# A change to a kernel

A Trainium2 kernel in Tile for eight cores. Each change is traced through the code before it is run; then its result is given, and at the end why.

## The inputs

From the reference program:

~~~python
kernel_name = 'mk_prb_d2_jaxref_r8_a4b85e'
~~~

The reference program's inputs, by name, type and shape, before any split over the cores:

~~~text
L0_attn_x: bfloat16 [32, 256, 128]
L0_attn_Wq: bfloat16 [128, 128]
L0_attn_Wk: bfloat16 [128, 128]
L0_attn_Wv: bfloat16 [128, 128]
L0_attn_Wo: bfloat16 [128, 128]
L0_attn_bo: bfloat16 [128]
L0_ffn_W_qkv: bfloat16 [128, 384]
L0_ffn_b_qkv: bfloat16 [384]
L0_ffn_W_gate: bfloat16 [128, 8]
L0_ffn_b_gate: bfloat16 [8]
L0_ffn_W_experts: bfloat16 [8, 128, 128]
L0_ffn_b_experts: bfloat16 [8, 128]
L1_attn_w_qkv: bfloat16 [384, 128]
L1_attn_w_out: bfloat16 [128, 128]
L1_ffn_w_gate: bfloat16 [352, 128]
L1_ffn_w_up: bfloat16 [352, 128]
L1_ffn_w_down: bfloat16 [128, 352]
~~~

## The kernel

This version passes the check below.

~~~python
import numpy as np
from concourse import mybir
import concourse.bass as bass
from concourse.masks import make_identity
F32 = mybir.dt.float32
F16 = mybir.dt.float16
BF = mybir.dt.bfloat16
I32 = mybir.dt.int32
A = mybir.AluOpType
AF = mybir.ActivationFunctionType
AX = mybir.AxisListType
HA, HK, HB, HG, HD = 8.30552932, 1.00422505, -0.36296846, 0.32713824, -1.89198251
FS = 2.0 ** 15
LN_FS = float(np.log(FS))
FMAX = float(FS * (1 - np.arccos(0.999) / np.pi) ** 16)
FMIN = float(FS * (1 - np.arccos(-0.999) / np.pi) ** 16)
GUARD = 1e-5
SLIM = 9.0
W8 = ("core_a", "core_b", "hbm")
def input_shard_spec():
    return {"L0_attn_x": (W8, None, None)}
def kernel(tc, ins, outs):
    nc = tc.nc
    V, S, P, T, SY = nc.vector, nc.scalar, nc.gpsimd, nc.tensor, nc.sync
    out = outs[0]
    from contextlib import ExitStack
    with ExitStack() as st:
        cst = st.enter_context(tc.tile_pool(name="cst", bufs=1))
        wk = st.enter_context(tc.tile_pool(name="wk", bufs=2))
        sc = st.enter_context(tc.tile_pool(name="sc", bufs=2, space=bass.MemoryType.PSUM))
        pop = st.enter_context(tc.tile_pool(name="pop", bufs=2, space=bass.MemoryType.PSUM))
        ms = st.enter_context(tc.tile_pool(name="ms", bufs=2, space=bass.MemoryType.PSUM))
        def ctile(shape, dt, name):
            return cst.tile(shape, dt, name=name)
        def SCT():
            return sc.tile([128, 1024], F32, name="sct")
        def MST(dt=F32):
            return ms.tile([128, 512 if dt == F32 else 1024], dt, name="mst")
        x = ctile([128, 4, 2, 128], BF, "x")
        xin = ins["L0_attn_x"]
        wqkv = ctile([128, 384], BF, "wqkv")
        wsq = ctile([128, 4, 128], BF, "wsq")
        bq = ctile([128, 2], BF, "bq")
        brow = ctile([1, 128 + 8 + 128], BF, "brow")
        wgate = ctile([128, 8], BF, "wgate")
        wexp = ctile([128, 8, 128], BF, "wexp")
        bexp = ctile([8, 128], BF, "bexp")
        w1 = ctile([128, 3, 128], BF, "w1")
        w1o = ctile([128, 128], BF, "w1o")
        wf = ctile([128, 1120], BF, "wf")
        V.memset(wf[:], 0.0)
        SY.dma_start(out=x[:, 0], in_=xin[0].rearrange("(p t) d -> p t d", t=2))
        S.dma_start(out=wqkv[:], in_=ins["L0_ffn_W_qkv"][:, :])
        S.dma_start(out=bq[:], in_=ins["L0_ffn_b_qkv"][0:256].rearrange("(a p) -> p a", p=128))
        SY.dma_start(out=x[:, 1], in_=xin[1].rearrange("(p t) d -> p t d", t=2))
        SY.dma_start(out=brow[:, 0:128], in_=ins["L0_ffn_b_qkv"][256:384].rearrange("(o n) -> o n", o=1))
        for i, n in enumerate(("L0_attn_Wq", "L0_attn_Wk", "L0_attn_Wv", "L0_attn_Wo")):
            (S, SY)[i % 2].dma_start(out=wsq[:, i], in_=ins[n][:, :])
        for b in (2, 3):
            SY.dma_start(out=x[:, b], in_=xin[b].rearrange("(p t) d -> p t d", t=2))
        SY.dma_start(out=wgate[:], in_=ins["L0_ffn_W_gate"][:, :])
        SY.dma_start(out=brow[:, 128:136], in_=ins["L0_ffn_b_gate"][:].rearrange("(o n) -> o n", o=1))
        SY.dma_start(out=brow[:, 136:264], in_=ins["L0_attn_bo"][:].rearrange("(o n) -> o n", o=1))
        SY.dma_start(out=wexp[:], in_=ins["L0_ffn_W_experts"][:, :, :].rearrange("e d f -> d e f"))
        SY.dma_start(out=bexp[:], in_=ins["L0_ffn_b_experts"][:, :])
        SY.dma_start(out=w1[:], in_=ins["L1_attn_w_qkv"][:, :].rearrange("(a p) d -> p a d", p=128))
        SY.dma_start(out=w1o[:], in_=ins["L1_attn_w_out"][:, :])
        for i, n in enumerate(("L1_ffn_w_gate", "L1_ffn_w_up")):
            SY.dma_start(out=wf[:, 384 * i:384 * i + 256].rearrange("p (a d) -> p a d", a=2),
                         in_=ins[n][0:256, :].rearrange("(a p) d -> p a d", p=128))
            SY.dma_start(out=wf[0:96, 384 * i + 256:384 * i + 384], in_=ins[n][256:352, :])
        SY.dma_start(out=wf[:, 768:1120], in_=ins["L1_ffn_w_down"][:, :])
        ET = mybir.EngineType
        LE = "natural_log_exp_and_others"
        order = st.enter_context(ExitStack())
        order.enter_context(tc.manual_schedule(engines={ET.Activation, ET.DVE}))
        S.preload_act_table_set(LE)
        idf = ctile([128, 128], F32, "idf")
        make_identity(nc, idf[:])
        id16 = ctile([128, 128], F16, "id16")
        V.tensor_copy(id16[:], idf[:])
        idb = ctile([128, 128], BF, "idb")
        V.tensor_copy(idb[:], idf[:])
        eps5 = ctile([128, 1], F32, "eps5")
        V.memset(eps5[:], 1e-5)
        tiny = ctile([128, 1], F32, "tiny")
        V.memset(tiny[:], 1e-12)
        idL = ctile([128, 128], F16, "idL")
        V.tensor_scalar(idL[:], idf[:], HA / HB, None, A.mult)
        idU = ctile([128, 128], F16, "idU")
        V.tensor_scalar(idU[:], idf[:], HD / HB, None, A.mult)
        one16 = ctile([16, 128], BF, "one16")
        V.memset(one16[:], 1.0)
        nhalf = ctile([128, 2], F32, "nhalf")
        P.memset(nhalf[:], -0.5)
        mk = ctile([128, 4], F32, "mk")
        V.tensor_reduce(mk[:], idf[:].rearrange("p (g j d) -> p j g d", g=4, j=4), AX.XY, A.add)
        ones = ctile([1, 128], F16, "ones")
        V.memset(ones[:], 1.0)
        wT = ctile([128, 4, 128], BF, "wT")
        pt = MST(BF)
        for i in range(4):
            T.transpose(pt[:, 128 * i:128 * i + 128], wsq[:, i], idb[:])
        V.tensor_copy(wT[:], pt[:, 0:512])
        wvv = ctile([128, 256], BF, "wvv")
        V.tensor_copy(wvv[:, 0:128], wT[:, 2])
        V.tensor_copy(wvv[:, 128:256], wqkv[:, 256:384])
        def ln_stats(src, tagp):
            n = len(src)
            bs = wk.tile([128, n, 6], F32, name="bs" + tagp)
            mv = wk.tile([128, n, 2], F32, name="mv" + tagp)
            for i in range(n):
                V.bn_stats(bs[:, i], src[i])
            for i in range(n):
                V.bn_aggr(mv[:, i], bs[:, i])
            return mv
        sqb = ctile([128, 1], F32, "sqb")
        V.memset(sqb[:], 0.5 + GUARD)
        hkb = ctile([128, 1], F32, "hkb")
        V.memset(hkb[:], HK)
        hgb = ctile([128, 1], F32, "hgb")
        V.memset(hgb[:], HG + LN_FS)
        xnT = ctile([128, 8, 128], F16, "xnT")
        xnL = ctile([128, 8, 128], F16, "xnL")
        qk = ctile([128, 4, 1024], F16, "qk")
        qhi = ctile([128, 4, 4, 256], F16, "qhi")
        qlo = ctile([128, 4, 4, 256], F16, "qlo")
        ks = ctile([128, 4, 256], F16, "ks")
        qs = ctile([128, 4, 4, 256], F16, "qs")
        vv = ctile([128, 8, 2, 16, 9], F16, "vv")
        P.memset(vv[:, :, :, :, 8:9], 1.0)
        bqs = ctile([128, 2], F32, "bqs")
        V.tensor_copy(bqs[:], bq[:])
        V.tensor_scalar(bqs[:, 0:1], bqs[:, 0:1], float(8 ** -0.5), None, A.mult)
        hs = ctile([128, 16], BF, "hs")
        hsf = ctile([128, 16], F32, "hsf")
        V.tensor_reduce(hsf[:], idf[:].rearrange("p (h d) -> p h d", d=8), AX.X, A.add)
        V.tensor_copy(hs[:], hsf[:])
        qkm = ctile([16, 4, 2], F32, "qkm")
        def pA(b):
            xs = [x[:, b, 0], x[:, b, 1]]
            mv = ln_stats(xs, "a")
            rs = wk.tile([128, 2], F32, name="rsa")
            S.activation(rs[:], mv[:, :, 1], AF.Ln, bias=eps5[:], scale=1.0)
            S.activation(rs[:], rs[:], AF.Exp, scale=-0.5)
            xh = wk.tile([128, 2, 2, 128], F16, name="xh", tag="C")
            for i in range(2):
                V.tensor_scalar(xh[:, 0, i], xs[i], mv[:, i, 0:1], rs[:, i:i + 1], A.subtract, A.mult)
            xf = wk.tile([128, 2, 128], F32, name="xf", tag="D")
            for i in range(2):
                V.tensor_scalar(xf[:, i], xs[i], mv[:, i, 0:1], rs[:, i:i + 1], A.subtract, A.mult)
            V.tensor_tensor(xh[:, 1], xf[:], xh[:, 0], A.subtract)
            for hl, dst in ((0, xnT), (1, xnL)):
                pt = MST(F16)
                for i in range(2):
                    T.transpose(pt[:, 128 * i:][:, 0:128], xh[:, hl, i], id16[:])
                V.tensor_copy(dst[:, 2 * b:2 * b + 2].rearrange("p i t -> p (i t)"), pt[:, 0:256])
        def pB(b):
            pq = MST()
            rhs = xnT[:, 2 * b:2 * b + 2].rearrange("p t d -> p (t d)")
            T.matmul(pq[:, 0:256], wqkv[:, 0:128], rhs, start=True, stop=True)
            T.matmul(pq[:, 256:512], wqkv[:, 128:256], rhs, start=True, stop=True)
            qe = wk.tile([128, 256], F16, name="qe")
            V.tensor_scalar(qe[:], pq[:, 0:256], float(8 ** -0.5), bqs[:, 0:1], A.mult, A.add)
            for j in range(4):
                V.tensor_scalar(qs[:, j, b], qe[:], mk[:, j:j + 1], None, A.mult)
            V.tensor_scalar(ks[:, b], pq[:, 256:512], bqs[:, 1:2], None, A.add)
            pv_ = MST()
            for t in range(2):
                T.matmul(pv_[:, 256 * t:256 * t + 256], xnT[:, 2 * b + t], wvv[:], start=True, stop=False)
                T.matmul(pv_[:, 256 * t + 128:256 * t + 256], ones[:], brow[:, 0:128], start=False, stop=True)
            V.tensor_copy(vv[:, 2 * b:2 * b + 2, :, :, 0:8].rearrange("p t a h d -> p (t a) h d"), pv_[:].rearrange("p (ta h d) -> p ta h d", h=16, d=8))
            sq2 = wk.tile([128, 2, 256], BF, name="sq2", tag="E")
            P.tensor_tensor(sq2[:, 0], qe[:], qe[:], A.mult)
            P.tensor_tensor(sq2[:, 1], ks[:, b], ks[:, b], A.mult)
            pn = MST()
            T.matmul(pn[0:16, :], hs[:], sq2[:].rearrange("p a t -> p (a t)"), start=True, stop=True)
            V.tensor_reduce(qkm[:, b], pn[0:16, :].rearrange("p (a t) -> p a t", a=2), AX.X, A.max)
        pqs, h16s = {}, {}
        def pCa(b):
            pq = MST()
            for t in range(2):
                T.matmul(pq[:, 256 * t:256 * t + 256], xnT[:, 2 * b + t], wT[:, 0:2].rearrange("p a d -> p (a d)"), start=True, stop=False)
                T.matmul(pq[:, 256 * t:256 * t + 256], xnL[:, 2 * b + t], wT[:, 0:2].rearrange("p a d -> p (a d)"), start=False, stop=True)
            sq = wk.tile([128, 512], F32, name="sq", tag="A")
            S.activation(sq[:], pq[:], AF.Square)
            n2 = wk.tile([128, 64], F32, name="n2")
            V.tensor_reduce(n2[:], sq[:].rearrange("p (h d) -> p h d", d=8), AX.X, A.add)
            V.tensor_scalar(n2[:], n2[:], 1e-12, None, A.max)
            pqs[b] = (pq, n2)
        def pCb(b):
            pq, n2 = pqs[b]
            S.activation(n2[:], n2[:], AF.Ln)
            S.activation(n2[:], n2[:], AF.Exp, scale=-0.5)
            qh = wk.tile([128, 64, 8], F32, name="qh", tag="B")
            V.tensor_tensor(qh[:], pq[:].rearrange("p (h d) -> p h d", d=8), n2[:].unsqueeze(2).broadcast_to([128, 64, 8]), A.mult)
            h16 = wk.tile([128, 2, 512], F16, name="h16", tag="C")
            qf = qh[:].rearrange("p h d -> p (h d)")
            V.tensor_copy(h16[:, 0], qf)
            V.tensor_tensor(h16[:, 1], qf, h16[:, 0], A.subtract)
            pt = MST(F16)
            for hl in range(2):
                for a in range(2):
                    for t in range(2):
                        T.transpose(pt[:, 128 * (4 * hl + 2 * a + t):][:, 0:128], h16[:, hl, 256 * t + 128 * a:256 * t + 128 * a + 128], id16[:])
            h16s[b] = pt
        def pCc(b):
            S.copy(qk[:, b], h16s[b][:])
            for j in range(4):
                V.tensor_scalar(qhi[:, j, b], qk[:, b, 0:256], mk[:, j:j + 1], None, A.mult)
                V.tensor_scalar(qlo[:, j, b], qk[:, b, 512:768], mk[:, j:j + 1], None, A.mult)
        pA(0)
        pB(0)
        pA(1)
        u = ctile([128, 2, 8, 1024], F32, "u")
        heads = [(g0 + e, j) for j in range(4) for g0 in (0, 2) for e in range(2)]
        def cscore(pst, ui, b, full):
            for kt in range(2):
                kk = slice(256 + 128 * kt, 256 + 128 * kt + 128)
                kl = slice(768 + 128 * kt, 768 + 128 * kt + 128)
                for term in range(3 if full else 1):
                    for e in range(2):
                        g, j = heads[2 * ui + e]
                        r = slice(32 * g, 32 * g + 32)
                        T.matmul(pst[:, 512 * e + 256 * kt:][:, 0:256], qk[r, b, kl if term == 1 else kk],
                                 (qlo if term == 2 else qhi)[r, j, b],
                                 start=full and term == 0, stop=(term == 2) if full else kt == 1, tile_position=(32 * g, 0))
        def sqrt_pass(b):
            for ui in range(8):
                pst = SCT()
                cscore(pst, ui, b, True)
                S.activation(u[:, b % 2, ui], pst[:], AF.Sqrt, bias=sqb[:], scale=-0.5)
        res = ctile([128, 4, 2, 128], BF, "res")
        epsd = float(1e-6 * FS)
        sc128 = float(128 ** -0.5)
        x1s = ctile([128, 2, 2, 128], F32, "x1s")
        xTs = ctile([128, 2, 512], F16, "xTs")
        tvs = ctile([128, 2, 512], F16, "tvs")
        pTs = ctile([128, 2, 512], F16, "pTs")
        os16 = ctile([128, 8, 128], F16, "os16")
        def pv(po, b, a, ui, Pt):
            for e in range(2):
                g, j = heads[2 * ui + e]
                h = 4 * g + j
                for t in range(2):
                    for kt in range(2):
                        T.matmul(po[:, t, h], Pt[:, 512 * e + 256 * kt + 128 * t:][:, 0:128], vv[:, 2 * b + kt, a, h],
                                 start=(kt == 0), stop=(kt == 1))
        def soft(b, hooks={}):
            po = pop.tile([128, 2, 16, 9], F32, name="po")
            for ui in range(8):
                pst = SCT()
                for kt in range(2):
                    for e in range(2):
                        g, j = heads[2 * ui + e]
                        r = slice(32 * g, 32 * g + 32)
                        T.matmul(pst[:, 512 * e + 256 * kt:][:, 0:256], ks[r, b, 128 * kt:128 * kt + 128], qs[r, j, b],
                                 start=True, stop=True, tile_position=(32 * g, 0))
                p4 = wk.tile([128, 1024], F16, name="p4", tag="B")
                S.activation(p4[:], pst[:], AF.Exp)
                pv(po, b, 1, ui, p4)
                for f in hooks.get(ui, ()):
                    f()
            rd = wk.tile([128, 2, 16], F32, name="rds")
            V.reciprocal(rd[:], po[:, :, :, 8])
            for t in range(2):
                V.tensor_tensor(os16[:, 2 * b + t].rearrange("p (h d) -> p h d", d=8), po[:, t, :, 0:8], rd[:, t].unsqueeze(2).broadcast_to([128, 16, 8]), A.mult)
        def cexp(po, b, ui, ul):
            u16, L = ul
            pst = SCT()
            for e in range(2):
                es = slice(512 * e, 512 * e + 512)
                T.matmul(pst[:, es], idU[:], u16[:, es], start=True, stop=False)
                T.matmul(pst[:, es], idL[:], L[:, es], start=False, stop=False)
            cscore(pst, ui, b, False)
            p4 = wk.tile([128, 1024], F16, name="p4", tag="B")
            S.activation(p4[:], pst[:], AF.Exp, bias=hgb[:], scale=HB)
            V.tensor_scalar(p4[:], p4[:], FMIN, FMAX, A.max, A.min)
            pv(po, b, 0, ui, p4)
        def cos(b, hooks={}):
            po = pop.tile([128, 2, 16, 9], F32, name="po")
            prev = []
            for ui in range(8):
                uu = u[:, b % 2, ui]
                u16 = wk.tile([128, 1024], F16, name="u16")
                P.tensor_copy(u16[:], uu)
                L = wk.tile([128, 1024], F16, name="L", tag="A")
                S.activation(L[:], uu, AF.Ln, bias=hkb[:], scale=-1.0)
                if prev:
                    cexp(po, b, ui - 1, prev)
                prev = (u16, L)
                for f in hooks.get(ui, ()):
                    f()
            cexp(po, b, 7, prev)
            return po
        def fix(b):
            for t in range(2):
                V.copy_predicated(os16[:, 2 * b + t], flag[:].broadcast_to([128, 128]), oslow[:, 2 * b + t])
        def l1a(b, po):
            x1 = x1s[:, b % 2]
            for t in range(2):
                i = 2 * b + t
                rd = wk.tile([128, 16], F32, name="rd")
                V.tensor_scalar(rd[:], po[:, t, :, 8], epsd, None, A.add)
                V.reciprocal(rd[:], rd[:])
                oc = wk.tile([128, 16, 8], F16, name="oc")
                V.tensor_tensor(oc[:], po[:, t, :, 0:8], rd[:].unsqueeze(2).broadcast_to([128, 16, 8]), A.mult)
                pt = MST(F16)
                T.transpose(pt[:, 0:128], oc[:].rearrange("p h d -> p (h d)"), id16[:])
                oT = wk.tile([128, 128], F16, name="oT")
                V.tensor_copy(oT[:], pt[:, 0:128])
                px = MST()
                T.matmul(px[:, 0:128], oT[:], wT[:, 3], start=True, stop=False)
                T.matmul(px[:, 0:128], ones[:], brow[:, 136:264], start=False, stop=False)
                T.matmul(px[:, 0:128], cT[:, i], bexp[:], start=False, stop=False)
                T.matmul(px[:, 0:128], idb[:], x[:, b, t], start=False, stop=False)
                T.matmul(px[:, 0:128], id16[:], os16[:, i], start=False, stop=False)
                for e in range(8):
                    T.matmul(px[:, 0:128], id16[:], ysc[:, i, e], start=False, stop=(e == 7))
                V.tensor_copy(x1[:, t], px[:, 0:128])
            mv = ln_stats([x1[:, 0], x1[:, 1]], "b")
            rs = wk.tile([128, 2], F32, name="rsb")
            P.tensor_scalar(rs[:], mv[:, :, 1], 1e-5, None, A.add)
            P.tensor_tensor(rs[:], rs[:], nhalf[:, 0:2], A.pow)
            x2 = wk.tile([128, 2, 128], F32, name="x2", tag="D")
            x216 = wk.tile([128, 2, 128], F16, name="x216")
            for t in range(2):
                V.tensor_scalar(x2[:, t], x1[:, t], mv[:, t, 0:1], rs[:, t:t + 1], A.subtract, A.mult)
            V.tensor_copy(x216[:], x2[:])
            xq = wk.tile([128, 2, 128], F16, name="xq")
            quant(x2[:].rearrange("p t (n s) -> p (t n) s", s=16), xq[:].rearrange("p t (n s) -> p (t n) s", s=16), 16, "x", V)
            pt = MST(F16)
            for t in range(2):
                T.transpose(pt[:, 128 * t:128 * t + 128], x216[:, t], id16[:])
                T.transpose(pt[:, 256 + 128 * t:256 + 128 * t + 128], xq[:, t], id16[:])
            xT = xTs[:, b % 2]
            V.tensor_copy(xT, pt[:, 0:512])
            pa = MST()
            T.matmul(pa[:, 0:256], Gm[:], xT[:, 0:256], start=True, stop=True)
            for t in range(2):
                T.matmul(pa[:, 256 + 128 * t:256 + 128 * t + 128], xT[:, 128 * t:128 * t + 128], Wvo[:], start=True, stop=True)
            tv = tvs[:, b % 2]
            V.tensor_copy(tv, pa[:])
            pS = MST()
            for t in range(2):
                T.matmul(pS[:, 256 * t:256 * t + 256], tv[:, 128 * t:128 * t + 128], xT[:, 0:256], start=True, stop=False)
                T.matmul(pS[:, 256 * t:256 * t + 256], idb[:], cm[:, t], start=False, stop=True)
            nm = wk.tile([128, 2], F32, name="nm")
            V.tensor_reduce(nm[:], pS[:].rearrange("p (t k) -> p t k", t=2), AX.X, A.max)
            V.tensor_scalar(nm[:], nm[:], -sc128, None, A.mult)
            pSs[b] = (pS, nm)
        pSs = {}
        def l1b(b):
            pS, nm = pSs[b]
            rsum = wk.tile([128, 2], F32, name="rsum")
            pr = wk.tile([128, 2, 256], F16, name="pr", tag="C")
            for t in range(2):
                S.activation(pr[:, t], pS[:, 256 * t:256 * t + 256], AF.Exp, bias=nm[:, t:t + 1], scale=sc128, accum_out=rsum[:, t:t + 1])
            V.reciprocal(rsum[:], rsum[:])
            dg = wk.tile([128, 2, 128], F16, name="dg")
            for t in range(2):
                V.tensor_scalar(dg[:, t], id16[:], rsum[:, t:t + 1], None, A.mult)
            pp = MST()
            for t in range(2):
                for kt in range(2):
                    T.matmul(pp[:, 256 * t + 128 * kt:][:, 0:128], pr[:, t, 128 * kt:128 * kt + 128], dg[:, t], start=True, stop=True)
            V.tensor_copy(pTs[:, b % 2], pp[:])
        gus = {}
        hhs = ctile([128, 2, 2, 352], F32, "hhs")
        def f1(b):
            xT = xTs[:, b % 2]
            for t in range(2):
                pst = SCT()
                T.matmul(pst[:, 0:352], xT[:, 256 + 128 * t:256 + 128 * t + 128], wgu[:, 0], start=True, stop=True)
                T.matmul(pst[:, 512:864], xT[:, 256 + 128 * t:256 + 128 * t + 128], wgu[:, 1], start=True, stop=True)
                hh = hhs[:, b % 2, t]
                S.activation(hh, pst[:, 0:352], AF.Tanh, scale=0.5)
                V.scalar_tensor_tensor(hh, hh, 1.0, pst[:, 0:352], A.add, A.mult)
                V.tensor_tensor(hh, hh, pst[:, 512:864], A.mult)
        def f2(b):
            tv, pT, x1 = tvs[:, b % 2], pTs[:, b % 2], x1s[:, b % 2]
            for t in range(2):
                hh = hhs[:, b % 2, t]
                hq = wk.tile([128, 352], F16, name="hq")
                quant(hh.rearrange("p (n s) -> p n s", s=16), hq[:].rearrange("p (n s) -> p n s", s=16), 22, "h", V if b == 3 and t == 0 else P)
                pt = MST(F16)
                for a in range(3):
                    n = 128 if a < 2 else 96
                    T.transpose(pt[0:n, 128 * a:128 * a + 128], hq[:, 128 * a:128 * a + n], id16[:])
                hT = wk.tile([128, 3, 128], F16, name="hT")
                V.tensor_copy(hT[:, 0:2], pt[:, 0:256].rearrange("p (a t) -> p a t", a=2))
                V.tensor_copy(hT[0:96, 2], pt[0:96, 256:384])
                pf = MST()
                for kt in range(2):
                    T.matmul(pf[:, 0:128], pT[:, 256 * t + 128 * kt:][:, 0:128], tv[:, 256 + 128 * kt:256 + 128 * kt + 128], start=(kt == 0), stop=False)
                for a in range(3):
                    n = 128 if a < 2 else 96
                    T.matmul(pf[:, 0:128], hT[0:n, a], wdn[0:n, a], start=False, stop=(a == 2))
                V.tensor_tensor(res[:, b, t], pf[:, 0:128], x1[:, t], A.add)
        order.close()
        order.enter_context(tc.manual_schedule(engines={ET.Activation}))
        soft(0, {0: [lambda: pCa(0)], 1: [lambda: pB(1)], 2: [lambda: pCb(0)], 3: [lambda: pA(2)], 5: [lambda: pCc(0)]})
        soft(1, {0: [lambda: pCa(1)], 1: [lambda: pB(2)], 2: [lambda: pCb(1)], 3: [lambda: pA(3)], 5: [lambda: pCc(1)]})
        soft(2, {0: [lambda: pCa(2)], 1: [lambda: pB(3)], 2: [lambda: pCb(2)], 5: [lambda: pCc(2)]})
        soft(3, {0: [lambda: pCa(3)], 2: [lambda: pCb(3)], 5: [lambda: pCc(3)]})
        pg = MST()
        lg = ctile([128, 8, 8], F32, "lg")
        for i in range(8):
            T.matmul(pg[:, 8 * i:8 * i + 8], xnT[:, i], wgate[:], start=True, stop=False)
            T.matmul(pg[:, 8 * i:8 * i + 8], xnL[:, i], wgate[:], start=False, stop=False)
            T.matmul(pg[:, 8 * i:8 * i + 8], ones[:], brow[:, 128:136], start=False, stop=True)
        V.tensor_copy(lg[:].rearrange("p i e -> p (i e)"), pg[:, 0:64])
        m8 = ctile([128, 8, 8], F32, "m8")
        rp = ctile([128, 8, 8], F32, "rp")
        for i in range(8):
            V.max(m8[:, i], lg[:, i])
        ex = ctile([128, 8, 8], F32, "ex")
        V.tensor_tensor(ex[:], lg[:], m8[:, :, 0:1].broadcast_to([128, 8, 8]), A.subtract)
        S.activation(ex[:], ex[:], AF.Exp)
        gs = ctile([128, 8], F32, "gs")
        V.tensor_reduce(gs[:], ex[:], AX.X, A.add)
        V.reciprocal(gs[:], gs[:])
        ix = ctile([128, 8, 8], mybir.dt.uint32, "ix")
        for i in range(8):
            V.max_index(ix[:, i], m8[:, i], lg[:, i])
        ixf = ctile([128, 8, 8], F32, "ixf")
        V.tensor_copy(ixf[:], ix[:])
        io = ctile([128, 8], F32, "io")
        P.iota(io[:], pattern=[[1, 8]], base=0, channel_multiplier=0, allow_small_or_imprecise_dtypes=True)
        rp2 = ctile([128, 8, 8], F32, "rp2")
        iob = io[:].unsqueeze(1).broadcast_to([128, 8, 8])
        V.tensor_tensor(rp[:], ixf[:, :, 0:1].broadcast_to([128, 8, 8]), iob, A.is_equal)
        V.tensor_tensor(rp2[:], ixf[:, :, 1:2].broadcast_to([128, 8, 8]), iob, A.is_equal)
        V.tensor_tensor(rp[:], rp[:], rp2[:], A.add)
        V.tensor_tensor(ex[:], ex[:], rp[:], A.mult)
        cb = ctile([128, 8, 8], F32, "cb")
        V.tensor_tensor(cb[:], ex[:], gs[:].unsqueeze(2).broadcast_to([128, 8, 8]), A.mult)
        cb16 = ctile([128, 8, 8], F16, "cb16")
        V.tensor_copy(cb16[:], cb[:])
        cT = ctile([8, 8, 128], F16, "cT")
        pt = MST(F16)
        for i in range(8):
            T.transpose(pt[0:8, 128 * i:128 * i + 128], cb16[:, i], id16[:])
        V.tensor_copy(cT[:].rearrange("p i t -> p (i t)"), pt[0:8, :])
        flag = ctile([128, 1], I32, "flag")
        vi = ctile([16, 2], F32, "vi")
        V.tensor_reduce(vi[:], qkm[:].rearrange("p b a -> p a b"), AX.X, A.max)
        V.tensor_tensor(vi[:, 0:1], vi[:, 0:1], vi[:, 1:2], A.mult)
        vb = ctile([16, 1], BF, "vb")
        V.tensor_scalar(vb[:], vi[:, 0:1], SLIM ** 2, None, A.is_gt)
        pn = MST()
        T.matmul(pn[:, 0:1], one16[:], vb[:], start=True, stop=True)
        V.tensor_copy(flag[:], pn[:, 0:1])
        oslow = ctile([128, 8, 128], F16, "oslow")
        P.memset(oslow[:], 0.0)
        fv = nc.values_load(flag[0:1, 0:1], engines={ET.PE, ET.Activation, ET.DVE}, min_val=0, max_val=16)
        sqrt_pass(0)
        def quant(src, dst, n, tg, E, tie=None):
            am = wk.tile([128, n], F32, name="am" + tg)
            V.tensor_reduce(am[:], src, AX.X, A.max, apply_absolute_value=True)
            sl = wk.tile([128, n], F32, name="sl" + tg)
            V.tensor_scalar(sl[:], am[:], 1.0 / 6.0, 1e-12, A.mult, A.max)
            iv = wk.tile([128, n], F32, name="iv" + tg)
            V.reciprocal(iv[:], sl[:])
            if tie is not None:
                V.tensor_scalar(iv[:], iv[:], tie, None, A.mult)
            y = wk.tile([128, n, 16], F32, name="y" + tg)
            E.tensor_tensor(y[:], src, iv[:].unsqueeze(2).broadcast_to([128, n, 16]), A.mult)
            cc = wk.tile([128, n, 16], F32, name="cc" + tg)
            V.tensor_scalar(cc[:].bitcast(I32), y[:].bitcast(I32), 0x7F800000, None, A.bitwise_and)
            V.tensor_scalar(cc[:], cc[:], 1.0, 1.5 * 2.0 ** 22, A.max, A.mult)
            E.tensor_tensor(y[:], y[:], cc[:], A.add)
            E.tensor_tensor(y[:], y[:], cc[:], A.subtract)
            E.tensor_tensor(dst, y[:], sl[:].unsqueeze(2).broadcast_to([128, n, 16]), A.mult)
        cm = ctile([128, 2, 256], BF, "cm")
        P.memset(cm[:], 0.0)
        for t in range(2):
            P.affine_select(out=cm[:, t].rearrange("p (s k) -> p s k", s=2), in_=cm[:, t].rearrange("p (s k) -> p s k", s=2),
                            compare_op=A.is_ge, fill=-1e30, base=t, pattern=[[-1, 2], [-2, 128]], channel_multiplier=2)
        wfq = ctile([128, 1120], F16, "wfq")
        for c0, n in ((0, 24), (384, 24), (768, 22)):
            quant(wf[:, c0:c0 + 16 * n].rearrange("p (n s) -> p n s", s=16), wfq[:, c0:c0 + 16 * n].rearrange("p (n s) -> p n s", s=16), n, "h", P, tie=1.0 - 2.0 ** -20)
        wgu = ctile([128, 2, 352], F16, "wgu")
        for i in range(2):
            pt = MST(F16)
            for a in range(3):
                n = 128 if a < 2 else 96
                T.transpose(pt[:, 128 * a:128 * a + n], wfq[0:n, 384 * i + 128 * a:384 * i + 128 * a + 128], id16[0:n, 0:n])
            V.tensor_scalar(wgu[:, i], pt[:, 0:352], (1.0, 0.5)[i], None, A.mult)
        wdn = ctile([128, 3, 128], F16, "wdn")
        pt = MST(F16)
        for a in range(3):
            n = 128 if a < 2 else 96
            T.transpose(pt[0:n, 128 * a:128 * a + 128], wfq[:, 768 + 128 * a:768 + 128 * a + n], id16[:])
        V.tensor_copy(wdn[:, 0:2], pt[:, 0:256])
        V.tensor_copy(wdn[0:96, 2], pt[0:96, 256:384])
        Gm = ctile([128, 128], F16, "Gm")
        Wvo = ctile([128, 128], F16, "Wvo")
        w1oT = ctile([128, 128], BF, "w1oT")
        pt = MST(BF)
        T.transpose(pt[:, 0:128], w1o[:], idb[:])
        V.tensor_copy(w1oT[:], pt[:, 0:128])
        pt = MST()
        T.matmul(pt[:, 0:128], w1[:, 0], w1[:, 1], start=True, stop=True)
        T.matmul(pt[:, 128:256], w1[:, 2], w1oT[:], start=True, stop=True)
        V.tensor_copy(Gm[:], pt[:, 0:128])
        V.tensor_copy(Wvo[:], pt[:, 128:256])
        sqrt_pass(1)
        ysc = cst.tile([128, 8, 8, 128], F16, name="ysc", tag="big")
        for i in range(8):
            pst = SCT()
            for h in range(2):
                T.matmul(pst[:, 512 * h:512 * h + 512], xnT[:, i], wexp[:, 4 * h:4 * h + 4].rearrange("p e f -> p (e f)"), start=True, stop=True)
            V.tensor_tensor(ysc[:, i], pst[:].rearrange("p (e f) -> p e f", e=8), cb[:, i].unsqueeze(2).broadcast_to([128, 8, 128]), A.mult)
        with tc.If(fv > 0):
            for i in range(8):
                b, t = i // 2, i % 2
                for g in range(4):
                    r = slice(32 * g, 32 * g + 32)
                    pst = SCT()
                    for j in range(4):
                        T.matmul(pst[:, 256 * j:256 * j + 256], qs[r, j, b, 128 * t:128 * t + 128], ks[r, b], start=True, stop=True, tile_position=(32 * g, 0))
                    nm4 = wk.tile([128, 4], F32, name="nm4")
                    V.tensor_reduce(nm4[:], pst[:].rearrange("p (j k) -> p j k", j=4), AX.X, A.max)
                    V.tensor_scalar(nm4[:], nm4[:], -1.0, None, A.mult)
                    pe_ = wk.tile([128, 1024], F16, name="pe_", tag="B")
                    for j in range(4):
                        S.activation(pe_[:, 256 * j:256 * j + 256], pst[:, 256 * j:256 * j + 256], AF.Exp, bias=nm4[:, j:j + 1])
                    pt = MST(F16)
                    for c in range(8):
                        T.transpose(pt[:, 128 * c:128 * c + 128], pe_[:, 128 * c:128 * c + 128], id16[:])
                    pTt = wk.tile([128, 1024], F16, name="pTt", tag="A")
                    V.tensor_copy(pTt[:], pt[:])
                    pf = MST()
                    for j in range(4):
                        for kt in range(2):
                            T.matmul(pf[:, 9 * j:9 * j + 9], pTt[:, 256 * j + 128 * kt:][:, 0:128], vv[:, 2 * b + kt, 1, 4 * g + j], start=kt == 0, stop=kt == 1)
                    o4 = wk.tile([128, 4, 9], F32, name="o4")
                    V.tensor_copy(o4[:].rearrange("p j d -> p (j d)"), pf[:, 0:36])
                    r4 = wk.tile([128, 4], F32, name="r4")
                    V.reciprocal(r4[:], o4[:, :, 8])
                    V.tensor_tensor(oslow[:, i, 32 * g:32 * g + 32].rearrange("p (j d) -> p j d", j=4), o4[:, :, 0:8], r4[:].unsqueeze(2).broadcast_to([128, 4, 8]), A.mult)
        S.preload_act_table_set(LE)
        po = cos(0)
        fix(0)
        l1a(0, po)
        po = cos(1, {7: [lambda: l1b(0)]})
        fix(1)
        l1a(1, po)
        fix(2)
        fix(3)
        sqrt_pass(2)
        sqrt_pass(3)
        S.preload_act_table_set("exp_and_others")
        l1b(1)
        f1(0)
        f1(1)
        f2(0)
        f2(1)
        S.preload_act_table_set(LE)
        po = cos(2)
        l1a(2, po)
        po = cos(3, {7: [lambda: l1b(2)]})
        l1a(3, po)
        S.preload_act_table_set("exp_and_others")
        f1(2)
        f2(2)
        l1b(3)
        f1(3)
        f2(3)
        order.close()
        every = cst.tile([128, 4, 8, 256], BF, name="every", tag="big")
        with tc.collective(replica_groups=[list(range(8))], shared_outs=[every[:, b] for b in range(4)], sems=4) as cc:
            for b in range(4):
                cc.remote_dma_broadcast_einops(every[:, b], res[:, b].rearrange("p t d -> p (t d)"), remote_sem=cc.sems[b], repeat="R p f -> S p R f")
                cc.wait_inc(cc.sems[b], 16, acquire=[every[:, b]])
        for b in range(4):
            SY.dma_start(out=out[:, :, :].rearrange("(r b) (p t) d -> p b r (t d)", b=4, t=2)[:, b], in_=every[:, b])
~~~

## The check

Each version is built for the chip and then run in the instruction-level simulator with its race detector on. The run must end, and the outputs must be finite and agree with the reference within bounds. A version can fail by a data race, a semaphore race, a deadlock, NaN or inf, wrong values, a read of memory that it has not written, or a refusal by the build. The simulator fills memory that was never written with NaN and refuses most reads of bytes that still belong to an earlier tile. Tile gives a tile its slot at its first write; tiles of one tag take their slots in the order in which the code first writes them, while other ready work may be reordered; a deadlock over slots is found when the kernel is built.

## Change 1, to the kernel above

~~~diff
--- before.py
+++ after.py
@@ -122,9 +122,8 @@
         V.memset(hgb[:], HG + LN_FS)
         xnT = ctile([128, 8, 128], F16, "xnT")
         xnL = ctile([128, 8, 128], F16, "xnL")
-        qk = ctile([128, 4, 1024], F16, "qk")
-        qhi = ctile([128, 4, 4, 256], F16, "qhi")
-        qlo = ctile([128, 4, 4, 256], F16, "qlo")
+        kst = ctile([96, 2, 4, 256], F16, "kst")
+        qst = ctile([96, 4, 2, 4, 256], F16, "qst")
         ks = ctile([128, 4, 256], F16, "ks")
         qs = ctile([128, 4, 4, 256], F16, "qs")
         vv = ctile([128, 8, 2, 16, 9], F16, "vv")
@@ -194,42 +193,44 @@
             S.activation(n2[:], n2[:], AF.Exp, scale=-0.5)
             qh = wk.tile([128, 64, 8], F32, name="qh", tag="B")
             V.tensor_tensor(qh[:], pq[:].rearrange("p (h d) -> p h d", d=8), n2[:].unsqueeze(2).broadcast_to([128, 64, 8]), A.mult)
-            h16 = wk.tile([128, 2, 512], F16, name="h16", tag="C")
-            qf = qh[:].rearrange("p h d -> p (h d)")
-            V.tensor_copy(h16[:, 0], qf)
-            V.tensor_tensor(h16[:, 1], qf, h16[:, 0], A.subtract)
-            pt = MST(F16)
-            for hl in range(2):
-                for a in range(2):
+            h16 = wk.tile([128, 2, 2, 4, 3, 32], F16, name="h16", tag="C")
+            qf = qh[:].rearrange("p (t a g h) d -> p t a g (h d)", t=2, a=2, g=4)
+            for a in range(2):
+                for t in range(2):
+                    V.tensor_copy(h16[:, t, a, :, 0], qf[:, t, a])
+                    P.tensor_copy(h16[:, t, a, :, 2 - a], h16[:, t, a, :, 0])
+                    V.tensor_tensor(h16[:, t, a, :, 1 + a], qf[:, t, a], h16[:, t, a, :, 0], A.subtract)
+            h16s[b] = []
+            for a in range(2):
+                pt = MST(F16)
+                for g in range(4):
                     for t in range(2):
-                        T.transpose(pt[:, 128 * (4 * hl + 2 * a + t):][:, 0:128], h16[:, hl, 256 * t + 128 * a:256 * t + 128 * a + 128], id16[:])
-            h16s[b] = pt
+                        T.transpose(pt[0:96, 256 * g + 128 * t:][:, 0:128], h16[:, t, a, g].rearrange("p c r -> p (c r)"), id16[:])
+                h16s[b].append(pt)
         def pCc(b):
-            S.copy(qk[:, b], h16s[b][:])
+            qt = wk.tile([96, 1024], F16, name="qt", tag="u16")
+            S.copy(qt[:], h16s[b][0][0:96, :])
+            V.tensor_copy(kst[:, b % 2].rearrange("p g t -> p (g t)"), h16s[b][1][0:96, :])
             for j in range(4):
-                V.tensor_scalar(qhi[:, j, b], qk[:, b, 0:256], mk[:, j:j + 1], None, A.mult)
-                V.tensor_scalar(qlo[:, j, b], qk[:, b, 512:768], mk[:, j:j + 1], None, A.mult)
+                V.tensor_scalar(qst[:, j, b % 2].rearrange("p g t -> p (g t)"), qt[:], mk[0:96, j:j + 1], None, A.mult)
         pA(0)
         pB(0)
         pA(1)
         u = ctile([128, 2, 8, 1024], F32, "u")
         heads = [(g0 + e, j) for j in range(4) for g0 in (0, 2) for e in range(2)]
-        def cscore(pst, ui, b, full):
+        def cscore(pst, ui, b, first):
             for kt in range(2):
-                kk = slice(256 + 128 * kt, 256 + 128 * kt + 128)
-                kl = slice(768 + 128 * kt, 768 + 128 * kt + 128)
-                for term in range(3 if full else 1):
-                    for e in range(2):
-                        g, j = heads[2 * ui + e]
-                        r = slice(32 * g, 32 * g + 32)
-                        T.matmul(pst[:, 512 * e + 256 * kt:][:, 0:256], qk[r, b, kl if term == 1 else kk],
-                                 (qlo if term == 2 else qhi)[r, j, b],
-                                 start=full and term == 0, stop=(term == 2) if full else kt == 1, tile_position=(32 * g, 0))
-        def sqrt_pass(b):
+                for e in range(2):
+                    g, j = heads[2 * ui + e]
+                    T.matmul(pst[:, 512 * e + 256 * kt:][:, 0:256], kst[:, b % 2, g, 128 * kt:128 * kt + 128], qst[:, j, b % 2, g],
+                             start=first, stop=first or kt == 1)
+        def sqrt_pass(b, hooks={}):
             for ui in range(8):
                 pst = SCT()
                 cscore(pst, ui, b, True)
                 S.activation(u[:, b % 2, ui], pst[:], AF.Sqrt, bias=sqb[:], scale=-0.5)
+                for f in hooks.get(ui, ()):
+                    f()
         res = ctile([128, 4, 2, 128], BF, "res")
         epsd = float(1e-6 * FS)
         sc128 = float(128 ** -0.5)
@@ -282,7 +283,7 @@
             prev = []
             for ui in range(8):
                 uu = u[:, b % 2, ui]
-                u16 = wk.tile([128, 1024], F16, name="u16")
+                u16 = wk.tile([128, 1024], F16, name="u16", tag="u16")
                 P.tensor_copy(u16[:], uu)
                 L = wk.tile([128, 1024], F16, name="L", tag="A")
                 S.activation(L[:], uu, AF.Ln, bias=hkb[:], scale=-1.0)
@@ -399,10 +400,10 @@
                 V.tensor_tensor(res[:, b, t], pf[:, 0:128], x1[:, t], A.add)
         order.close()
         order.enter_context(tc.manual_schedule(engines={ET.Activation}))
-        soft(0, {0: [lambda: pCa(0)], 1: [lambda: pB(1)], 2: [lambda: pCb(0)], 3: [lambda: pA(2)], 5: [lambda: pCc(0)]})
-        soft(1, {0: [lambda: pCa(1)], 1: [lambda: pB(2)], 2: [lambda: pCb(1)], 3: [lambda: pA(3)], 5: [lambda: pCc(1)]})
-        soft(2, {0: [lambda: pCa(2)], 1: [lambda: pB(3)], 2: [lambda: pCb(2)], 5: [lambda: pCc(2)]})
-        soft(3, {0: [lambda: pCa(3)], 2: [lambda: pCb(3)], 5: [lambda: pCc(3)]})
+        soft(0, {0: [lambda: pCa(0)], 1: [lambda: pB(1)], 2: [lambda: pCb(0)], 3: [lambda: pA(2)], 4: [lambda: pCc(0)]})
+        soft(1, {0: [lambda: pCa(1)], 1: [lambda: pB(2)], 2: [lambda: pCb(1)], 3: [lambda: pA(3)], 4: [lambda: pCc(1)]})
+        soft(2, {1: [lambda: pB(3)]})
+        soft(3)
         pg = MST()
         lg = ctile([128, 8, 8], F32, "lg")
         for i in range(8):
@@ -507,7 +508,7 @@
         V.tensor_copy(Wvo[:], pt[:, 128:256])
         sqrt_pass(1)
         ysc = cst.tile([128, 8, 8, 128], F16, name="ysc", tag="big")
-        for i in range(8):
+        def moe(i):
             pst = SCT()
             for h in range(2):
                 T.matmul(pst[:, 512 * h:512 * h + 512], xnT[:, i], wexp[:, 4 * h:4 * h + 4].rearrange("p e f -> p (e f)"), start=True, stop=True)
@@ -541,15 +542,15 @@
                     V.reciprocal(r4[:], o4[:, :, 8])
                     V.tensor_tensor(oslow[:, i, 32 * g:32 * g + 32].rearrange("p (j d) -> p j d", j=4), o4[:, :, 0:8], r4[:].unsqueeze(2).broadcast_to([128, 4, 8]), A.mult)
         S.preload_act_table_set(LE)
-        po = cos(0)
-        fix(0)
+        po = cos(0, {2 * i + 1: [lambda i=i: moe(i)] for i in range(4)})
+        for i in range(4):
+            fix(i)
         l1a(0, po)
-        po = cos(1, {7: [lambda: l1b(0)]})
-        fix(1)
+        po = cos(1, {0: [lambda: pCa(2), lambda: moe(4)], 2: [lambda: pCb(2), lambda: moe(5)], 4: [lambda: pCc(2), lambda: moe(6)],
+                     5: [lambda: pCa(3)], 6: [lambda: moe(7)], 7: [lambda: l1b(0)]})
+        pCb(3)
         l1a(1, po)
-        fix(2)
-        fix(3)
-        sqrt_pass(2)
+        sqrt_pass(2, {3: [lambda: pCc(3)]})
         sqrt_pass(3)
         S.preload_act_table_set("exp_and_others")
         l1b(1)
~~~

### Trace

1. Hunks in order.
- `qk`, `qhi`, `qlo` go. `kst` [96,2,4,256] and `qst` [96,4,2,4,256] arrive, both indexed by `b % 2`.
- `pCb`: `h16` becomes [128,2,2,4,3,32] (tag C). Two `MST` tiles replace one and are kept as a list.
- `pCc`: new `qt` [96,1024] with tag "u16", then a mask into `qst` and a copy into `kst`.
- `cscore`: one K=96 matmul per (kt, e), with no tile_position. `sqrt_pass` gains hooks.
- `cos`: `u16` gets an explicit tag.
- Hook tables: `pCc(0)` and `pCc(1)` move to ui 4. Batches 2 and 3 leave `soft`.
- The expert loop becomes `moe(i)`, called from the `cos` hooks. All `fix` calls follow `cos(0)`. `pCa/pCb/pCc` of 2 and 3 go into `cos(1)`, after it, and into `sqrt_pass(2)`.

2. Space per partition. Removed: 3 × 8192 = 24576 B. Added: `kst` 4096, `qst` 16384, and two C slots growing from 2048 to 3072 (+2048), 22528 in all. `qt` is 2048 B, the same as `u16`. The total falls by 2048 B, so space closes.

3. Is the three-term score preserved? For a=0 (q): c0 = hi, `2 - a` = 2 is hi, `1 + a` = 1 is lo, giving (hi, lo, hi). For a=1 (k): c0 hi, c1 hi, c2 lo, giving (hi, hi, lo). The K=96 product is hi·hi + lo·hi + hi·lo, the old three terms. All three c positions are written for each (t, a), so no transpose reads unwritten bytes.

4. Indices. `qh` has 64 groups, split (t a g h) = 2,2,4,4, which matches old columns 256t + 128a + 32g + 8h + d. The transpose input is 96 contiguous columns, (c r). The output goes to `pt[0:96, 256g + 128t : +128]`, g up to 3, ending at 1024 F16 = 2 KiB, one bank. `qt` is therefore (g t), matching both rearranges. Mask: `mk[p,j]` is 1 where (p mod 32)//8 == j, so row 32c + 8h + d passes exactly when h = j, for all three c. Rows 96 to 127 of `pt` are never read.

5. Legality. `P.tensor_copy` works SBUF to SBUF, so GpSimd's lack of PSUM access is not touched. `S.copy` and `V.tensor_copy` read F16 from PSUM at element-aligned addresses, which the Trainium skill's PSUM page allows. Each matmul has both operands on partitions 0–95. The output is 256 fp32 columns inside one bank.

6. Accumulation flags. In `sqrt_pass`, each (e, kt) region gets one matmul with start and stop True. A later start clears its bank's bits, but nothing accumulates there afterwards, so data stands (the PSUM page: bits are cleared, not data). In `cexp`, `idU` starts the whole 512 columns, `idL` adds, and `cscore` with `first=False` adds per 256 columns, stopping at kt = 1. This closes.

7. Double buffering of `kst`/`qst`. Slot 0 holds b=0: read by `sqrt_pass(0)` and `cos(0)`, then overwritten by `pCc(2)` in `cos(1)`, which reads slot 1. Slot 1 holds b=1: its last read is `cexp(7)` of `cos(1)`, and `pCc(3)` writes at ui 3 of `sqrt_pass(2)`, which reads slot 0. `sqrt_pass(3)` follows. `cos(2)` and `cos(3)` read 0 and 1. No batch is read after replacement.

8. PSUM `ms` slots in `soft(0)`. Two slots, and `pCb(0)` now keeps both until `pCc(0)`. Does `pA(2)` at ui 3 deadlock? Its transposes need a slot, freed by `S.copy` or by the `kst` copy on DVE in `pCc(0)`. Activation order is fixed: Ln and Exp of `pA(2)`, exp of ui 4, then `S.copy`. The Ln and Exp need only statistics; the exp of ui 4 needs `ks`, `qs` of batch 0. None needs the delayed transposes. PE and DVE are outside the manual schedule here, so PE can go on to ui 4's matmuls first. Either copy frees a slot and `pA(2)` proceeds. `soft(1)` repeats this with `pA(3)`.

9. `cos(1)` is tighter: `l1a(0)` leaves `pS` in one slot until `l1b(0)` at ui 7. One slot remains.
- ui 0: `pq(2)` takes it. The Square releases nothing yet; `qh` at ui 2 does.
- ui 2: the first `pt` takes the slot. The second waits.
- ui 4: `S.copy` needs only `h16s[b][0]`, so it runs and frees the slot. The second `pt` is filled, then freed by the `kst` copy on DVE.
- ui 5: `pq(3)` takes it, and Square runs.
- ui 7: the exps of `l1b(0)` free `pS`; `pp` uses that slot.
- `pCb(3)`: `qh` frees `pq(3)`, and the two `pt` tiles take both slots.
No Activation instruction waits on one placed after it.

10. After that, `l1a(1)` comes in code before `pCc(3)` but needs an `ms` slot held until it. `l1a` issues no Activation instruction. The queue holds `pCb(3)`'s Ln and Exp, square roots 0 to 3 of batch 2, then `S.copy`. Those roots need `kst` slot 0, `u` slot 0 (last read in `cos(0)`) and `sc` slots. So the copy is reached, and the `kst` copy on DVE, which waits for none of these roots, frees a slot for `l1a(1)` too. This suspicion closes.

11. `wk` tags.
- "u16" at ui 4 of `cos(1)`: `qt` takes the slot of `u16(3)`, freed by `cexp(3)`. `u16(5)` waits for `u16(4)` or `qt`; the four `qst` multiplies free `qt`, and `cexp(4)` does not need `u16(5)`.
- Tag A: L(0) and `sq(2)` fill both slots. L(1) precedes the exp of `cexp(0)` on Activation, but `n2`'s reduction frees `sq`. At ui 5, `sq(3)` takes L(4)'s slot and is freed likewise before L(6).
- Tag B: `qh` sits between `p4(1)` and `p4(2)` and is freed by the writes into `h16`, which need no PSUM.
- Tag C: `h16(2)`, `pr(0)`, `h16(3)`. `h16(2)` is freed after its second `pt`, before ui 5.

12. Moved work. `ysc` is first written by `moe(0)` in `cos(0)`; `moe(0..3)` run at ui 1, 3, 5, 7. `l1a(0)` reads i = 0, 1 and `l1a(1)` reads 2, 3. `moe(4..7)` run at ui 0, 2, 4, 6 of `cos(1)`, before `l1a(2)`. `lambda i=i` binds the index. `moe` takes an `sc` tile, released by one DVE multiply. All `fix` calls come after the `If` block and before every `l1a`. The `If` block reads `qs`, `ks`, `vv`, written in `soft`; `pB(3)` remains at ui 1 of `soft(2)`, after `pA(3)`.

13. Activation tables. `pCb(2)` and `pCb(3)` use Ln and Exp before the square roots begin, under `LE`. Inside `sqrt_pass(2)` the hook adds only a copy; the ScalarE page lists copy as filler in every set. This closes.

14. Weighing. No race is found: every new buffer is a Tile tile with its writer before its reader. Arithmetic is the old sum, and `cexp` gains the two correction terms. The riskiest new access is the second `pt` of `pCb(2)` with `pS` still held; `S.copy(qt[:], h16s[b][0][0:96, :])`, reading only the first tile, closes it. Remaining doubt lies in how the scheduler defers `pA(2)`, `pA(3)` and `l1a(1)`, and in a 96-partition tile sharing a tag with a 128-partition one. The forecast is a pass.

Verdict before the run: it passes the check (chance of passing: 83 in 100).

### Result

The version passed the check.

## Why change 1 passed

A near version deadlocked:

~~~text
concourse.bass_interp.DeadlockException: Deadlock detected!
Tile every_4236 (needed by I-4238, InstRemoteDMABroadcastHostgenTriggerAnt from kernel.py::574) is waiting for a slot of tag 'big' of pool 'cst' (bufs=1); all of that tag's slots are held by ysc_1281.
Tile mst_2906 (needed by I-2907, InstMatmult from kernel.py::208) is waiting for a slot of tag 'mst' (without tag= or offset=, a tile's tag is its name) of pool 'ms' (bufs=2); all of that tag's slots are held by mst_2805, mst_2897.
[cut]
~~~

From that version to this one:

~~~diff
--- before.py
+++ after.py
@@ -401,6 +401,6 @@
         order.close()
         order.enter_context(tc.manual_schedule(engines={ET.Activation}))
-        soft(0, {0: [lambda: pCa(0)], 1: [lambda: pB(1)], 2: [lambda: pCb(0)], 3: [lambda: pA(2)], 5: [lambda: pCc(0)]})
-        soft(1, {0: [lambda: pCa(1)], 1: [lambda: pB(2)], 2: [lambda: pCb(1)], 3: [lambda: pA(3)], 5: [lambda: pCc(1)]})
+        soft(0, {0: [lambda: pCa(0)], 1: [lambda: pB(1)], 2: [lambda: pCb(0)], 3: [lambda: pA(2)], 4: [lambda: pCc(0)]})
+        soft(1, {0: [lambda: pCa(1)], 1: [lambda: pB(2)], 2: [lambda: pCb(1)], 3: [lambda: pA(3)], 4: [lambda: pCc(1)]})
         soft(2, {1: [lambda: pB(3)]})
         soft(3)
@@ -547,9 +547,9 @@
             fix(i)
         l1a(0, po)
-        po = cos(1, {0: [lambda: pCa(2), lambda: moe(4)], 2: [lambda: pCb(2), lambda: moe(5)], 3: [lambda: pCa(3)], 4: [lambda: moe(6)],
-                     5: [lambda: pCc(2)], 6: [lambda: moe(7)], 7: [lambda: l1b(0)]})
+        po = cos(1, {0: [lambda: pCa(2), lambda: moe(4)], 2: [lambda: pCb(2), lambda: moe(5)], 4: [lambda: pCc(2), lambda: moe(6)],
+                     5: [lambda: pCa(3)], 6: [lambda: moe(7)], 7: [lambda: l1b(0)]})
         pCb(3)
         l1a(1, po)
-        sqrt_pass(2, {5: [lambda: pCc(3)]})
+        sqrt_pass(2, {3: [lambda: pCc(3)]})
         sqrt_pass(3)
         S.preload_act_table_set("exp_and_others")
~~~

The tightest place is `cos(1)`. `ms` has two slots, and `l1a(0)` leaves `pS` in one of them until `l1b(0)` at ui 7. `pCb(2)` must therefore pass its two `pt` tiles through the single other slot. The second `pt` waits until `S.copy(qt[:], h16s[b][0][0:96, :])` has read the first.

Activation keeps program order under `tc.manual_schedule(engines={ET.Activation})`, and tiles of one tag are first written in code order. That decides the case, and it comes from the code and Tile's stated slot rule.

In the near version `pCa(3)` stood at ui 3 and `pCc(2)` at ui 5. The Square of `pCa(3)` came ahead of that copy on Activation, yet needed its `pq`, which follows the second `pt` in tag order. Second `pt`, copy, Square and `pq` form a cycle.

The message fits. `mst_2897` and `mst_2906` lie nine ids apart, one tile and eight transposes. The holder `mst_2805` is `pS` of batch 0: the 91 ids between it and `mst_2897` equal the tiles and instructions that the code makes from that `pS` to the first `pt` of `pCb(2)`. The wait on `every_4236` is downstream: `ysc` is read by later `l1a` calls.

Now `pCc(2)` is at ui 4 and `pCa(3)` at ui 5, so the copy precedes the Square. The original kernel used one `pt` per batch, in `soft`, before any `pS` existed. The near version got no further than the build.

On a chip. No chip run of this version is shown, and a pass in the simulator leaves that open.

The trace in hindsight. The forecast was right. Step 9 decided it: it kept `pS` in one slot, passed both `pt` tiles through the other, placed the copy at ui 4 ahead of `pq(3)` at ui 5, and concluded "No Activation instruction waits on one placed after it". That is the condition the near version broke. One clause is false but harmless: step 12 has `qs`, `ks` and `vv` written in `soft`, while those of batch 0 come from `pB(0)`, called before `soft(0)`, which is earlier still and leaves the step's conclusion standing. The space sum recounts to 24576 B removed and 22528 B added. Step 14 left open how `pA(2)`, `pA(3)` and `l1a(1)` are deferred and whether a 96-partition `qt` may share the "u16" tag; the pass settles both for the build and simulator. No step rested on left-out lines.

To carry over. When a tile is split in two in a pool where another tile is parked, check that the instruction freeing the first half comes, on an engine kept in program order, before any instruction that needs a later tile of the same tag.
